# Recommendation tower: embedding lookups, pairwise dot products, three-layer perceptron

A Trainium2 kernel in raw Bass, and a series of changes to it. Each change is traced through the code, then its result is given.

The kernel fills `emb` for 512 samples in four tiles of 128: twelve tables are looked up with one-hot matmuls on a high and a low part of each table, and the other rows are gathered by DMA and turned by the tensor engine. For each tile, 128 small matmuls in the `gram` step write pairwise dot products into two `acc` banks, the vector engine transposes them into `pairs`, and a hand-built pattern picks 351 products per sample into `z`. The `pairs` step turns `z` into `zt`, and `bottom`, `l1`, `l2` and `l3` compute the top layers. The tensor, scalar and vector engines each walk the same list `ORDER`, and only semaphores order one engine against another. The `ring` tensor gives two PSUM banks in alternation to the steps listed in `USES`.

## The inputs

The reference program's inputs, by name, type and shape:

~~~text
r_bottom_output: float32 [512, 128]
ids: int32 [512, 26]
tbl_0: float32 [125000, 128]
tbl_1: float32 [1000, 128]
tbl_2: float32 [1000, 128]
tbl_3: float32 [12500, 128]
tbl_4: float32 [1000, 128]
tbl_5: float32 [12500, 128]
tbl_6: float32 [12500, 128]
tbl_7: float32 [12500, 128]
tbl_8: float32 [1250, 128]
tbl_9: float32 [12500, 128]
tbl_10: float32 [12500, 128]
tbl_11: float32 [12500, 128]
tbl_12: float32 [1250, 128]
tbl_13: float32 [1250, 128]
tbl_14: float32 [12500, 128]
tbl_15: float32 [1250, 128]
tbl_16: float32 [1000, 128]
tbl_17: float32 [1000, 128]
tbl_18: float32 [1000, 128]
tbl_19: float32 [1250, 128]
tbl_20: float32 [1000, 128]
tbl_21: float32 [1000, 128]
tbl_22: float32 [1250, 128]
tbl_23: float32 [1250, 128]
tbl_24: float32 [1000, 128]
tbl_25: float32 [1000, 128]
W_top1: float32 [479, 512]
b_top1: float32 [512]
W_top2: float32 [512, 256]
b_top2: float32 [256]
W_top3: float32 [256, 1]
~~~

## The kernel

This version passes the check below.

~~~python
from contextlib import ExitStack
import concourse.bass as bass
from concourse import mybir
F32 = mybir.dt.float32
F32R = mybir.dt.float32r
I32 = mybir.dt.int32
I16 = mybir.dt.int16
ALU = mybir.AluOpType
ACT = mybir.ActivationFunctionType
B = 512
D = 128
TABLES = 26
NF = TABLES + 1
LANES = 128
TILES = B // LANES
Q = 4
QP = 32
FP = 28
U = LANES // Q
LOOKED_UP = [1, 2, 4, 8, 16, 17, 18, 12, 20, 21, 24, 25]
LONG = [8, 12]
NL = len(LOOKED_UP)
GATHERED = [i for i in range(TABLES) if i not in LOOKED_UP]
NG = len(GATHERED)
SLOTS = [i + 1 for i in GATHERED + LOOKED_UP] + [0]
GROUP = 4
GROUPS = [range(a, min(a + GROUP, NG)) for a in range(0, NG, GROUP)]
TURNS = len(GROUPS)
FIRST_TILES = 3
KP = 125
KCS = (8, 10)
MAX_KC = max(KCS)
MAX_HALF = MAX_KC // 2
SPREAD = 112
DELTAS = NF // 2
ZG = 9
ZC = NF // ZG
ZK = ZG * DELTAS
H1, H2 = 512, 256
M1, M2 = H1 // 128, H2 // 128
UNIT = 16
UNITS = U // UNIT
BANKS = 2
GPS = 2
TOP = 4
LOOK = 4
WARM_UP = 3
WARM_ON = 2
OH_RING = 4
PARTS = 2
PART = B // PARTS
HL_RING = 2
LAST = TILES - 1
RAW_RING = 4
FIRST = 4
FAR_RING = 3
def group(t, g):
    slots = GROUPS[g]
    return range(slots[0], NG + 1) if g == TURNS - 1 and t >= FIRST_TILES else slots
def looked_up(j):
    return FIRST_TILES * LANES if j == 0 else B
def slot_of(j):
    return NG + j
def chunks(j):
    return KCS[1] if LOOKED_UP[j] in LONG else KCS[0]
def base_column(j):
    return 1 if LOOKED_UP[j] in LONG else 0
def work_order():
    order = []
    behind = {2: (0, 0), 3: (0, 1), 5: (0, 2), 6: (0, 3), 7: (1, 0), 8: (1, 1)}
    order += [("compare", 0, 0)]
    for j in range(NL - 2):
        order += [("compare", j + 1, 0), ("look", j, 0)]
        if j in behind:
            order.append(("turn", *behind[j]))
    order.append(("compare", NL - 1, 0))
    order += [("part", NL - 2, 0), ("part", NL - 2, 1), ("part", NL - 1, 0), ("part", NL - 1, 1), ("turn", 1, 2),
              ("bottom", 0, 0), ("turn", 1, 3), ("gram", 0), ("turn", 2, 0), ("part", NL - 2, 2), ("part", NL - 2, 3),
              ("part", NL - 1, 2), ("part", NL - 1, 3), ("pairs", 0), ("bottom", 0, 1), ("gram", 1), ("turn", 2, 1),
              ("l1", 0, 0), ("l1", 0, 1), ("turn", 2, 2), ("l1", 0, 2), ("l1", 0, 3), ("turn", 2, 3), ("pairs", 1),
              ("bottom", 1, 0), ("l2", 0), ("gram", 2), ("bottom", 1, 1), ("l1", 1, 0), ("l1", 1, 1), ("turn", 3, 0),
              ("l1", 1, 2), ("l1", 1, 3), ("pairs", 2), ("turn", 3, 1), ("l2", 1), ("bottom", 2, 0), ("bottom", 2, 1),
              ("l1", 2, 0), ("l1", 2, 1), ("turn", 3, 2), ("turn", 3, 3), ("bottom", 3, 0), ("gram", 3), ("l1", 2, 2),
              ("l1", 2, 3), ("l2", 2), ("pairs", 3), ("bottom", 3, 1), ("l1", 3, 0), ("l1", 3, 1), ("columns", 0),
              ("l1", 3, 2), ("l1", 3, 3), ("l2", 3, 0), ("l2", 3, 1), ("l3", 3)]
    order = [step if len(step) == 3 else (*step, 0) for step in order]
    return order
ORDER = work_order()
USES = [s for s in ORDER if s[0] in ("turn", "pairs", "l2", "columns", "l3")]
def bank(step, i, part=0):
    return USES.index((step, i, part)) % BANKS
def top_bank(n):
    return GPS + (n + 2) % TOP
def look_bank(j):
    return (j - NL + 2) % LOOK
def spread_bank(j):
    return LOOK + j if j < 2 else look_bank(j)
def part_bank(j, samples):
    return look_bank(j) + 2 * samples
def paired(j):
    return j % 2 == 1
def by_act(j):
    return 0 < j < NL - 2 and (paired(j) or j >= FIRST)
def act_made(j):
    return sum(by_act(i) for i in range(j + 1))
def turn_count(t, g):
    return TURNS * t + g + 1
def tower(nc, bottom, ids, ids_t, ids_16, tables, w1, b1, w2, b2, b2_row, w3, w3_row, out):
    ctx = ExitStack()
    with ctx:
        def sb(name, shape, dt=F32):
            return ctx.enter_context(nc.sbuf_tensor(name, shape, dt))
        def sem(name):
            return ctx.enter_context(nc.semaphore(name))
        with (nc.sbuf_tensor("ids_b", [128, NL - FIRST, B], I16) as ids_b, nc.sbuf_tensor("far", [KP, FAR_RING, B], F32) as far,
              nc.sbuf_tensor("away", [KP, B], F32) as away, nc.sbuf_tensor("idt_h", [NL, B], I16) as idt_h,
              nc.sbuf_tensor("idt_i", [NL, B], I32) as idt_i, nc.sbuf_tensor("idt", [128, B], F32R) as idt,
              nc.sbuf_tensor("pick", [128, FIRST], F32R) as pick):
            pass
        pairs = sb("pairs", [128, 2, NF - 1 + DELTAS, QP])
        zt = sb("zt", [ZK, 2, ZC, LANES])
        h1 = sb("h1", [128, 2, M1, LANES])
        h2 = sb("h2", [128, M2, LANES])
        biased = sb("biased", [128, H2])
        weighted = sb("weighted", [128, H2])
        z = sb("z", [128, NF * DELTAS])
        y = sb("y", [128, LAST])
        y_rows = sb("y_rows", [LAST, LANES])
        y_last = sb("y_last", [1, LANES])
        ids_sb = sb("ids_sb", [128, TILES * TABLES], I32)
        bot = sb("bot", [128, B])
        rows = sb("rows", [128, TILES, NG + 1, D])
        emb = sb("emb", [128, TILES, LANES, FP])
        raw = sb("raw", [KP, RAW_RING, MAX_KC * D])
        hi = sb("hi", [KP, HL_RING, MAX_KC * D], F32R)
        lo = sb("lo", [KP, HL_RING, MAX_KC * D], F32R)
        onehot = sb("onehot", [KP, OH_RING, MAX_HALF, B], F32R)
        row_i = sb("row_i", [KP, len(KCS)], I32)
        scrap = sb("scrap", [KP, 1])
        neg_row = sb("neg_row", [KP, len(KCS)])
        ident = sb("ident", [128, 128])
        w1z = sb("w1z", [ZK, ZC, H1])
        w1b = sb("w1b", [128, H1])
        w2_sb = sb("w2_sb", [128, M1, H2])
        w3_sb = sb("w3_sb", [128, M2])
        b1_sb = sb("b1_sb", [128, M1])
        b2_sb = sb("b2_sb", [128, M2])
        w3_rows = sb("w3_rows", [128, H2])
        b2_rows = sb("b2_rows", [128, H2])
        ring = ctx.enter_context(nc.psum_tensor("ring", [128, BANKS, 512], F32))
        acc = ctx.enter_context(nc.psum_tensor("acc", [128, GPS + TOP, 512], F32))
        ids_in = sem("ids_in")
        bot_in = sem("bot_in")
        w1z_in = sem("w1z_in")
        w2_in = sem("w2_in")
        w1b_in = sem("w1b_in")
        first_raw_in = sem("first_raw_in")
        raw_in = [sem(f"raw_in{k}") for k in range(RAW_RING)]
        rows_in = [[sem(f"rows_in{t}_{g}") for g in range(TURNS)] for t in range(TILES)]
        out_done = sem("out_done")
        ident_set = sem("ident_set")
        ones_set = sem("ones_set")
        row_set = sem("row_set")
        row_ready = sem("row_ready")
        hi_ready = sem("hi_ready")
        lo_ready = sem("lo_ready")
        idb_in = [sem(f"idb_in{k}") for k in range((NL - FIRST) // 2)]
        idt_in = sem("idt_in")
        idt_zero = sem("idt_zero")
        idt_ready = sem("idt_ready")
        idt_stored = sem("idt_stored")
        pick_ready = sem("pick_ready")
        first_ready = sem("first_ready")
        ids_spread = sem("ids_spread")
        far_ready = sem("far_ready")
        away_ready = sem("away_ready")
        oh_dve = sem("oh_dve")
        oh_first = sem("oh_first")
        oh_act = sem("oh_act")
        oh_late = sem("oh_late")
        oh_used = sem("oh_used")
        part_done = sem("part_done")
        emb_part = sem("emb_part")
        turned = sem("turned")
        emb_look = sem("emb_look")
        emb_bot = sem("emb_bot")
        emb_turned = sem("emb_turned")
        gram_done = sem("gram_done")
        pairs_ready = sem("pairs_ready")
        z_ready = sem("z_ready")
        pairs_done = sem("pairs_done")
        zt_ready = sem("zt_ready")
        l1_done = sem("l1_done")
        h1_ready = sem("h1_ready")
        l2_done = sem("l2_done")
        h2_act = sem("h2_act")
        h2_dve = sem("h2_dve")
        h2_biased = sem("h2_biased")
        y_ready = sem("y_ready")
        y_turned = sem("y_turned")
        y_copied = sem("y_copied")
        l3_done = sem("l3_done")
        y_last_ready = sem("y_last_ready")
        block = ctx.enter_context(nc.Block())
        @block.sync
        def _(sp):
            def load_rows(j, c0, c1, landed):
                table = tables[LOOKED_UP[j]].rearrange("(p k) d -> p (k d)", k=chunks(j))
                for p0, p1 in ((0, SPREAD), (SPREAD, KP)):
                    sp.dma_start(raw[p0:p1, j % RAW_RING, c0 * D:c1 * D],
                                 table[p0:p1, c0 * D:c1 * D]).then_inc(landed, 16)
            def load_ids(k):
                sp.dma_start(ids_b[:, 2 * k:2 * k + 2, :].rearrange("p j b -> p (j b)"),
                             ids_16[FIRST + 2 * k:FIRST + 2 * k + 2, :].rearrange("j b -> (j b)").unsqueeze(0)
                             .broadcast_to([128, 2 * B])).then_inc(idb_in[k], 16)
            sp.dma_start(idt_i[:], ids_t).then_inc(idt_in, 16)
            load_rows(0, 0, chunks(0) // 2, first_raw_in)
            load_rows(0, chunks(0) // 2, chunks(0), raw_in[0])
            load_rows(1, 0, chunks(1), raw_in[1])
            load_rows(2, 0, chunks(2), raw_in[2])
            load_rows(3, 0, chunks(3), raw_in[3])
            sp.wait_ge(idt_stored, 16)
            load_ids(0)
            for j in range(RAW_RING, NL):
                sp.wait_ge(lo_ready, 2 * (j - RAW_RING + 1))
                load_rows(j, 0, chunks(j), raw_in[j % RAW_RING])
                if j % 2 and (j - 3) // 2 < len(idb_in):
                    load_ids((j - 3) // 2)
                if j == NL // 2 - 2:
                    sp.dma_start(bot[:], bottom).then_inc(bot_in, 16)
            sp.wait_ge(oh_used, 2 * (NL - 4))
            sp.dma_start(w1b[:], w1[ZC * ZK:, :]).then_inc(w1b_in, 16)
            sp.dma_start(b1_sb[:], b1).then_inc(w1z_in, 16)
            sp.dma_start(b2_sb[:], b2).then_inc(w2_in, 16)
            sp.dma_start(w3_sb[:], w3).then_inc(w2_in, 16)
            sp.dma_start(b2_rows[:], b2_row.broadcast_to([128, H2])).then_inc(w2_in, 16)
            sp.dma_start(w3_rows[:], w3_row.broadcast_to([128, H2])).then_inc(w2_in, 16)
            sp.dma_start(w1z[:, 0, :], w1[0:ZK, :]).then_inc(w1z_in, 16)
            sp.wait_ge(oh_used, 2 * (NL - 3))
            for c in range(1, ZC):
                sp.dma_start(w1z[:, c, :], w1[c * ZK:(c + 1) * ZK, :]).then_inc(w1z_in, 16)
            sp.wait_ge(oh_used, 2 * (NL - 3) + 1)
            sp.dma_start(w2_sb[:], w2.rearrange("(c k) n -> k c n", c=M1)).then_inc(w2_in, 16)
            sp.wait_ge(y_copied, 1)
            sp.dma_start(out[0:LAST * LANES, :].rearrange("(t p) o -> t (p o)", p=LANES), y_rows[:]).then_inc(out_done, 16)
            sp.wait_ge(y_last_ready, 1)
            sp.dma_start(out[LAST * LANES:, :].rearrange("b o -> o b"), y_last[:]).then_inc(out_done, 16)
            sp.wait_ge(out_done, 16 * 2)
        @block.gpsimd
        def _(pool):
            for a, n in enumerate(KCS):
                nc.gpsimd.iota(row_i[:, a:a + 1], pattern=[[1, 1]], base=0, channel_multiplier=n).then_inc(row_set, 1)
            pool.wait_ge(ones_set, 1)
            nc.gpsimd.affine_select(out=ident[:], in_=ident[:], compare_op=ALU.is_equal, fill=0.0, base=0,
                                    pattern=[[-1, 128]], channel_multiplier=1).then_inc(ident_set, 1)
            pool.wait_ge(ids_in, 16)
            for t in range(TILES):
                for g in range(TURNS):
                    for slot in group(t, g):
                        table = (GATHERED + LOOKED_UP)[slot]
                        col = t * TABLES + table
                        nc.gpsimd.indirect_dma_start(
                            out=rows[:, t, slot, :], out_offset=None, in_=tables[table],
                            in_offset=bass.IndirectOffsetOnAxis(ap=ids_sb[:, col:col + 1], axis=0),
                        ).then_inc(rows_in[t][g], 16)
        @block.scalar
        def _(act):
            def split(j, half=0):
                if j >= HL_RING:
                    act.wait_ge(oh_used, 2 * (j - HL_RING + 1))
                if j == 0:
                    each = chunks(0) // 2 * D
                    act.wait_ge(raw_in[0] if half else first_raw_in, 32)
                    part = slice(half * each, (half + 1) * each)
                    nc.scalar.copy(hi[:, 0, part], raw[:, 0, part]).then_inc(hi_ready, 1)
                    return
                act.wait_ge(raw_in[j % RAW_RING], 32 * (j // RAW_RING + 1))
                nc.scalar.copy(hi[:, j % HL_RING, 0:chunks(j) * D], raw[:, j % RAW_RING, 0:chunks(j) * D]
                               ).then_inc(hi_ready, 2)
            def difference(j):
                if j < FIRST:
                    act.wait_ge(ids_spread, j + 1)
                    of = acc[0:KP, spread_bank(j), 0:looked_up(j)]
                else:
                    act.wait_ge(idb_in[(j - FIRST) // 2], 16)
                    of = ids_b[0:KP, j - FIRST, :]
                if j >= FAR_RING:
                    act.wait_ge(oh_dve, 2 * (j - FAR_RING + 1))
                c = base_column(j)
                nc.scalar.activation(far[:, j % FAR_RING, 0:looked_up(j)], of, ACT.Identity,
                                     bias=neg_row[:, c:c + 1]).then_inc(far_ready, 1)
            act.dma_start(ids_sb[:], ids).then_inc(ids_in, 16)
            act.wait_ge(row_ready, 1)
            nc.scalar.activation(scrap[:], neg_row[:, 0:1], ACT.Abs)
            for step, t, part in ORDER:
                if step == "compare":
                    if t == 0:
                        difference(0)
                        act.wait_ge(idt_ready, 1)
                        act.dma_start(ids_16, idt_h[:]).then_inc(idt_stored, 16)
                        split(0, 0)
                        difference(1)
                        split(0, 1)
                    elif t < HL_RING:
                        split(t)
                    if by_act(t):
                        if act_made(t) > 1:
                            act.wait_ge(oh_act, act_made(t) - 1)
                        act.wait_ge(far_ready, t + 1)
                        nc.scalar.activation(away[:], far[:, t % FAR_RING, :], ACT.Abs).then_inc(away_ready, 1)
                        act.wait_ge(away_ready, act_made(t))
                        n = 2 * t
                        if n >= OH_RING:
                            act.wait_ge(oh_used, n - OH_RING + 1)
                        nc.scalar.activation(onehot[:, n % OH_RING, 0, :], away[:], ACT.Relu,
                                             bias=1.0, scale=-1.0).then_inc(oh_act, 1)
                    if 0 < t < NL - 1:
                        difference(t + 1)
                elif step == "look":
                    if t + HL_RING < NL:
                        split(t + HL_RING)
                    if paired(t):
                        first, b = slot_of(t - 1), look_bank(t - 1)
                        act.wait_ge(oh_used, 2 * (t + 1))
                        tiles = FIRST_TILES if t == 1 else TILES
                        nc.scalar.copy(emb[:, 0:tiles, :, first:first + 2],
                                       acc[:, b:b + 2, 0:tiles * LANES].rearrange("d j (t p) -> d t p j", t=tiles)
                                       ).then_inc(emb_look, 1 if t == 1 else 2)
                        if t == 1:
                            nc.scalar.copy(emb[:, tiles:, :, first + 1],
                                           acc[:, b + 1, tiles * LANES:].rearrange("d (t p) -> d t p", p=LANES)
                                           ).then_inc(emb_look, 1)
                    if t == NL // 2:
                        act.wait_ge(bot_in, 16)
                        nc.scalar.copy(emb[:, :, :, NF - 1].rearrange("d t (u q) -> d t q u", q=Q),
                                       bot[:].rearrange("d (t q u) -> d t q u", t=TILES, q=Q)).then_inc(emb_bot, 1)
                elif step == "part":
                    samples, half = divmod(part, 2)
                    if (t, part) == (NL - 2, 1):
                        act.wait_ge(part_done, 1)
                        nc.scalar.copy(emb[:, 0:TILES // PARTS, :, slot_of(t)],
                                       acc[:, part_bank(t, 0), 0:PART].rearrange("d (t p) -> d t p", p=LANES)
                                       ).then_inc(emb_part, 1)
                    if (t, half) == (NL - 1, 1):
                        if samples == 0:
                            act.wait_ge(part_done, 2)
                            for i in range(TILES // PARTS):
                                nc.scalar.copy(emb[:, i, :, slot_of(t)],
                                               acc[:, part_bank(t, 0), i * LANES:(i + 1) * LANES]).then_inc(emb_part, 1)
                            continue
                        first, b = slot_of(NL - 2), part_bank(NL - 2, samples)
                        act.wait_ge(part_done, samples + 2)
                        nc.scalar.copy(emb[:, samples * TILES // PARTS:(samples + 1) * TILES // PARTS, :, first:first + 2],
                                       acc[:, b:b + 2, 0:PART].rearrange("d j (t p) -> d t p j", p=LANES)
                                       ).then_inc(emb_part, 1)
                elif step == "turn":
                    act.wait_ge(turned, turn_count(t, part))
                    b = bank(step, t, part)
                    slots = group(t, part)
                    n = len(slots)
                    nc.scalar.copy(emb[:, t, :, slots[0]:slots[0] + n],
                                   ring[:, b, 0:n * LANES].rearrange("d (p f) -> d p f", f=n)
                                   ).then_inc(emb_turned, 1)
                elif step == "pairs":
                    if t >= 2:
                        act.wait_ge(l1_done, 2 * (t - 1))
                    act.wait_ge(pairs_done, t + 1)
                    b = bank(step, t)
                    nc.scalar.copy(zt[:, t % 2, :, :], ring[0:ZK, b, 0:ZC * LANES].rearrange("k (c p) -> k c p", c=ZC)
                                   ).then_inc(zt_ready, 1)
                elif step == "l1":
                    if t == 0:
                        act.wait_ge(w1z_in, 16 * (ZC + 1))
                    if t >= 2:
                        act.wait_ge(l2_done, t - 1)
                    half, m = divmod(part, M1 // 2)
                    if m == 0:
                        continue
                    act.wait_ge(l1_done, 2 * t + half + 1)
                    for n in range(M1 // 2):
                        m = M1 // 2 * half + n
                        nc.scalar.activation(h1[:, t % 2, m, :], acc[:, top_bank(2 * t + half), n * LANES:(n + 1) * LANES],
                                             ACT.Relu, bias=b1_sb[:, m:m + 1]).then_inc(h1_ready, 1)
                elif step == "l2" and (t, part) == (LAST, 0):
                    b = bank(step, t, part)
                    act.wait_ge(w2_in, 16 * 5)
                    act.wait_ge(l2_done, LAST + 1)
                    nc.scalar.activation(h2[:, 0, :], ring[:, b, 0:LANES], ACT.Relu,
                                         bias=b2_sb[:, 0:1]).then_inc(h2_act, 1)
                elif step == "columns":
                    act.wait_ge(y_turned, 1)
                    nc.scalar.copy(y_rows[:], ring[0:LAST, bank(step, t), 0:LANES]).then_inc(y_copied, 1)
                elif step == "l3":
                    act.wait_ge(l3_done, 1)
                    nc.scalar.copy(y_last[:], ring[0:1, bank(step, t), 0:LANES]).then_inc(y_last_ready, 1)
        @block.vector
        def _(dve):
            nc.vector.memset(ident[:], 1.0).then_inc(ones_set, 1)
            nc.vector.memset(idt[:].bitcast(F32), 0.0).then_inc(idt_zero, 1)
            dve.wait_ge(row_set, len(KCS))
            nc.vector.tensor_scalar(neg_row[:], row_i[:], -1.0, None, ALU.mult).then_inc(row_ready, 1)
            dve.wait_ge(ident_set, 1)
            nc.vector.tensor_copy(pick[:], ident[:, 0:FIRST]).then_inc(pick_ready, 1)
            dve.wait_ge(idt_in, 16)
            dve.wait_ge(idt_zero, 1)
            nc.vector.tensor_copy(idt[0:NL, :], idt_i[:]).then_inc(first_ready, 1)
            nc.vector.tensor_copy(idt_h[:], idt_i[:]).then_inc(idt_ready, 1)
            def rest(t, half):
                start, end = half * chunks(t) // 2 * D, (half + 1) * chunks(t) // 2 * D
                dve.wait_ge(hi_ready, 2 * t + half + 1)
                if t >= HL_RING:
                    dve.wait_ge(oh_used, 2 * (t - HL_RING + 1))
                nc.vector.tensor_tensor(lo[:, t % HL_RING, start:end], raw[:, t % RAW_RING, start:end],
                                        hi[:, t % HL_RING, start:end].bitcast(F32),
                                        ALU.subtract).then_inc(lo_ready, 1)
            for step, t, part in ORDER:
                if step == "compare":
                    dve.wait_ge(far_ready, t + 1)
                    for half in range(2):
                        n = 2 * t + half
                        if n >= OH_RING:
                            dve.wait_ge(oh_used, n - OH_RING + 1)
                        for k in range(1 if by_act(t) and half == 0 else 0, chunks(t) // 2):
                            c = half * chunks(t) // 2 + k
                            of = slice(0, looked_up(t) if t < NL - 2 else PART)
                            ins = nc.vector.tensor_scalar(onehot[:, n % OH_RING, k, of], far[:, t % FAR_RING, of], float(c),
                                                          None, ALU.is_equal)
                            if n == 0 and k < chunks(t) // 2 - 1:
                                ins.then_inc(oh_first, 1)
                        ins.then_inc(oh_dve, 1)
                        rest(t, half)
                    if t == NL - 1:
                        for n in range(2 * (NL - 2), 2 * NL):
                            j, half = divmod(n, 2)
                            for k in range(chunks(j) // 2):
                                c = half * chunks(j) // 2 + k
                                ins = nc.vector.tensor_scalar(onehot[:, n % OH_RING, k, PART:], far[:, j % FAR_RING, PART:],
                                                              float(c), None, ALU.is_equal)
                            ins.then_inc(oh_late, 1)
                elif step == "gram":
                    if t >= 2:
                        dve.wait_ge(z_ready, t - 1)
                    dve.wait_ge(gram_done, UNITS * (t + 1))
                    grams = acc[:, 0:UNITS, 0:UNIT * NF].rearrange("p n (u g) -> p g n u", g=NF)
                    nc.vector.transpose(pairs[:, t % 2, 0:NF - 1, :].rearrange("p g (n u) -> p g n u", n=UNITS),
                                        grams[:, 1:NF]).then_inc(pairs_ready, 1)
                    nc.vector.transpose(pairs[:, t % 2, NF - 1:, :].rearrange("p g (n u) -> p g n u", n=UNITS),
                                        grams[:, 0:DELTAS]).then_inc(pairs_ready, 1)
                    dve.wait_ge(pairs_ready, 2 * (t + 1))
                    if t:
                        dve.wait_ge(pairs_done, t)
                    start = pairs[:, t % 2, 0, 0:1]
                    picked = bass.AP(start.tensor, start.offset, [list(start.ap[0]), [QP + 1, NF], [QP, DELTAS]])
                    nc.vector.tensor_copy(z[:].rearrange("p (g e) -> p g e", g=NF), picked).then_inc(z_ready, 1)
                elif step == "l2" and t < LAST:
                    if t == 0:
                        dve.wait_ge(w2_in, 16 * 5)
                    if t:
                        dve.wait_ge(y_ready, t)
                    dve.wait_ge(l2_done, t + 1)
                    nc.vector.tensor_tensor(biased[:], ring[:, bank(step, t), 0:H2], b2_rows[:],
                                            ALU.add).then_inc(h2_biased, 1)
                    dve.wait_ge(h2_biased, t + 1)
                    nc.vector.scalar_tensor_tensor(weighted[:], biased[:], 0.0, w3_rows[:], ALU.max, ALU.mult,
                                                   accum_out=y[:, t:t + 1]).then_inc(y_ready, 1)
                elif step == "l2" and part == 1:
                    dve.wait_ge(l2_done, LAST + 2)
                    nc.vector.tensor_scalar(h2[:, 1, :], ring[:, bank(step, t, 1), 0:LANES],
                                            b2_sb[:, 1:2], 0.0, ALU.add, ALU.max).then_inc(h2_dve, 1)
        @block.tensor
        def _(pe):
            def wait_emptied(step, t, part=0):
                n = USES.index((step, t, part))
                if n < BANKS:
                    return
                was, i, g = USES[n - BANKS]
                if was == "turn":
                    pe.wait_ge(emb_turned, turn_count(i, g))
                elif was == "pairs":
                    pe.wait_ge(zt_ready, i + 1)
                elif was == "l2" and i < LAST:
                    pe.wait_ge(h2_biased, i + 1)
                elif was == "l2":
                    pe.wait_ge(h2_dve if g else h2_act, 1)
                elif was == "columns":
                    pe.wait_ge(y_copied, 1)
            def warm(count):
                for n in range(count):
                    nc.tensor.matmul(acc[:, look_bank(0), 0:LANES], ident[:], ident[:], start=True, stop=True)
            pe.wait_ge(ident_set, 1)
            warm(WARM_UP)
            for step, t, part in ORDER:
                b = bank(step, t, part) if step in ("turn", "pairs", "l2", "columns", "l3") else None
                if step == "compare":
                    if t > 0:
                        continue
                    pe.wait_ge(pick_ready, 1)
                    pe.wait_ge(first_ready, 1)
                    for n in range(FIRST):
                        nc.tensor.matmul(acc[:, spread_bank(n), 0:looked_up(n)], pick[:, n:n + 1].broadcast_to([128, 128]),
                                         idt[:, 0:looked_up(n)], start=True, stop=True).then_inc(ids_spread, 1)
                    warm(WARM_ON)
                elif step == "look":
                    if t >= LOOK:
                        pe.wait_ge(emb_look, (t - LOOK) // 2 * 2 + 2)
                    for half in range(2):
                        n = 2 * t + half
                        if n > 0:
                            pe.wait_ge(oh_dve, n + 1)
                        pe.wait_ge(hi_ready, n + 1)
                        for part_of in (hi, lo):
                            if part_of is lo:
                                pe.wait_ge(lo_ready, n + 1)
                            each = chunks(t) // 2
                            for i in range(each):
                                if n == 0 and part_of is hi:
                                    if i < each - 1:
                                        pe.wait_ge(oh_first, i + 1)
                                    else:
                                        pe.wait_ge(oh_dve, 1)
                                k = (i + 1) % each if half == 0 and by_act(t) else i
                                c = each * half + k
                                if part_of is hi and c == 0 and by_act(t):
                                    pe.wait_ge(oh_act, act_made(t))
                                mm = nc.tensor.matmul(acc[:, look_bank(t), 0:looked_up(t)], part_of[:, t % HL_RING, c * D:(c + 1) * D],
                                                      onehot[:, n % OH_RING, k, 0:looked_up(t)],
                                                      start=(half == 0 and i == 0 and part_of is hi),
                                                      stop=(half == 1 and i == each - 1 and part_of is lo))
                        mm.then_inc(oh_used, 1)
                elif step == "part":
                    samples, half = divmod(part, 2)
                    b = part_bank(t, samples)
                    if half == 0:
                        pe.wait_ge(emb_look, NL - 4 + 2 * samples)
                    n = 2 * t + half
                    if samples == 0:
                        pe.wait_ge(oh_dve, n + 1)
                        pe.wait_ge(hi_ready, n + 1)
                    else:
                        pe.wait_ge(oh_late, n - 2 * (NL - 2) + 1)
                    each = chunks(t) // 2
                    for part_of in (hi, lo):
                        if samples == 0 and part_of is lo:
                            pe.wait_ge(lo_ready, n + 1)
                        for i in range(each):
                            k = (i + 1) % each if half == 0 and by_act(t) else i
                            c = each * half + k
                            if samples == 0 and part_of is hi and c == 0 and by_act(t):
                                pe.wait_ge(oh_act, act_made(t))
                            mm = nc.tensor.matmul(acc[:, b, 0:PART], part_of[:, t % HL_RING, c * D:(c + 1) * D],
                                                  onehot[:, n % OH_RING, k, samples * PART:(samples + 1) * PART],
                                                  start=(half == 0 and i == 0 and part_of is hi),
                                                  stop=(half == 1 and i == each - 1 and part_of is lo))
                    if (t, half) == (NL - 1, 1) or (t, part) == (NL - 2, 1):
                        mm.then_inc(part_done, 1)
                elif step == "turn":
                    wait_emptied(step, t, part)
                    slots = group(t, part)
                    pe.wait_ge(rows_in[t][part], 16 * len(slots))
                    turn = ring[:, b, 0:len(slots) * LANES].rearrange("d (p f) -> d p f", f=len(slots))
                    for n, slot in enumerate(slots):
                        mm = nc.tensor.transpose(turn[:, :, n], rows[:, t, slot, :],
                                                 ident[:])
                    mm.then_inc(turned, 1)
                elif step == "gram":
                    if t == 0:
                        pe.wait_ge(emb_bot, 1)
                    pe.wait_ge(emb_part, t + 2 if t < TILES // PARTS else 4)
                    pe.wait_ge(emb_turned, turn_count(t, TURNS - 1))
                    for k in range(U):
                        unit, at = divmod(k, UNIT)
                        if t == 0 and k == UNIT:
                            pe.wait_ge(emb_part, 3)
                        if t and k == 0:
                            pe.wait_ge(pairs_ready, 2 * t)
                        for q in range(Q):
                            one = emb[:, t, Q * k + q, 0:NF]
                            mm = nc.tensor.matmul(acc[QP * q:QP * q + NF, unit, at * NF:(at + 1) * NF],
                                                  one, one, start=True, stop=True)
                        if at == UNIT - 1:
                            mm.then_inc(gram_done, 1)
                elif step == "pairs":
                    wait_emptied(step, t)
                    pe.wait_ge(z_ready, t + 1)
                    for c in range(ZC):
                        mm = nc.tensor.transpose(ring[0:ZK, b, c * LANES:(c + 1) * LANES],
                                                 z[:, c * ZK:(c + 1) * ZK], ident[:])
                    mm.then_inc(pairs_done, 1)
                elif step == "bottom":
                    n = 2 * t + part
                    if n == 0:
                        pe.wait_ge(w1b_in, 16)
                    if n == 2:
                        pe.wait_ge(emb_part, 4)
                    if n >= TOP:
                        pe.wait_ge(h1_ready, M1 // 2 * (n - TOP + 1))
                    for m in range(M1 // 2):
                        c = M1 // 2 * part + m
                        nc.tensor.matmul(acc[:, top_bank(n), m * LANES:(m + 1) * LANES], w1b[:, c * 128:(c + 1) * 128],
                                         bot[:, t * LANES:(t + 1) * LANES], start=(m == 0), stop=False)
                elif step == "l1":
                    half, m = divmod(part, M1 // 2)
                    if part == 0:
                        pe.wait_ge(zt_ready, t + 1)
                    if t == 0 and part == 0:
                        pe.wait_ge(w1z_in, 16 * (ZC + 1))
                    for c in range(ZC):
                        mm = nc.tensor.matmul(acc[:, top_bank(2 * t + half), m * LANES:(m + 1) * LANES],
                                              w1z[:, c, part * 128:(part + 1) * 128], zt[:, t % 2, c, :],
                                              start=False, stop=(m == M1 // 2 - 1 and c == ZC - 1))
                    if part % 2:
                        mm.then_inc(l1_done, 1)
                elif step == "l2" and t < LAST:
                    wait_emptied(step, t)
                    if t == 0:
                        pe.wait_ge(w2_in, 16 * 5)
                    for k in range(M1):
                        pe.wait_ge(h1_ready, M1 * t + k + 1)
                        mm = nc.tensor.matmul(ring[:, b, 0:H2], h1[:, t % 2, k, :], w2_sb[:, k, :], start=(k == 0),
                                              stop=(k == M1 - 1))
                    mm.then_inc(l2_done, 1)
                elif step == "l2":
                    if part == 0:
                        wait_emptied(step, t, 0)
                        wait_emptied(step, t, 1)
                        turns = [(0, 0), (1, 0), (0, 1), (1, 1), (2, 0), (3, 0)]
                    else:
                        turns = [(2, 1), (3, 1)]
                    for k, m in turns:
                        if m == 0:
                            pe.wait_ge(h1_ready, M1 * t + k + 1)
                        mm = nc.tensor.matmul(ring[:, bank(step, t, m), 0:LANES], w2_sb[:, k, m * 128:(m + 1) * 128],
                                              h1[:, t % 2, k, :], start=(k == 0), stop=(k == M1 - 1))
                    mm.then_inc(l2_done, 1)
                elif step == "columns":
                    wait_emptied(step, t)
                    pe.wait_ge(y_ready, LAST)
                    nc.tensor.transpose(ring[0:LAST, b, 0:LANES], y[:], ident[:]).then_inc(y_turned, 1)
                elif step == "l3":
                    wait_emptied(step, t)
                    for k in range(M2):
                        pe.wait_ge(h2_dve if k else h2_act, 1)
                        mm = nc.tensor.matmul(ring[0:1, b, 0:LANES], w3_sb[:, k:k + 1], h2[:, k, :],
                                              start=(k == 0), stop=(k == M2 - 1))
                    mm.then_inc(l3_done, 1)
def pair_rows():
    rows = []
    for g in range(NF):
        for delta in range(1, DELTAS + 1):
            i, j = sorted((SLOTS[g], SLOTS[(g + delta) % NF]))
            rows.append(i * (2 * NF - i - 1) // 2 + j - i - 1)
    return rows
def kernel(**inputs):
    import numpy as np
    import concourse.bacc as bacc
    from concourse.bass_utils import run_bass_kernel_spmd
    nc = bacc.Bacc("TRN2", target_bir_lowering=False, num_devices=1)
    arrays = {}
    def given(name, array):
        array = np.ascontiguousarray(array)
        arrays[name] = array
        return nc.dram_tensor(name, array.shape, mybir.dt.from_np(array.dtype), kind="ExternalInput").ap()
    w1 = np.asarray(inputs["W_top1"])
    order = pair_rows() + list(range(NF * DELTAS, w1.shape[0]))
    ids = np.asarray(inputs["ids"]).reshape(TILES, Q, U, TABLES).transpose(0, 2, 1, 3).reshape(TILES, LANES, TABLES)
    bottom_d = given("bottom_t", np.asarray(inputs["r_bottom_output"]).T)
    ids_d = given("ids", ids.transpose(1, 0, 2).reshape(LANES, TILES * TABLES))
    ids_t_d = given("ids_t", ids.reshape(B, TABLES).T[LOOKED_UP])
    ids_16_d = nc.dram_tensor("ids_16", (NL, B), I16, kind="Internal").ap()
    tables_d = [given(f"tbl_{i}", inputs[f"tbl_{i}"]) for i in range(TABLES)]
    w1_d = given("w1", w1[order])
    b1_d = given("b1", np.asarray(inputs["b_top1"]).reshape(M1, 128).T)
    w2_d = given("w2", inputs["W_top2"])
    b2_d = given("b2", np.asarray(inputs["b_top2"]).reshape(M2, 128).T)
    b2_row_d = given("b2_row", np.asarray(inputs["b_top2"]).reshape(1, H2))
    w3_row_d = given("w3_row", np.asarray(inputs["W_top3"]).reshape(1, H2))
    w3_d = given("w3", np.asarray(inputs["W_top3"]).reshape(M2, 128).T)
    out_d = nc.dram_tensor("out", (B, 1), F32, kind="ExternalOutput").ap()
    tower(nc, bottom_d, ids_d, ids_t_d, ids_16_d, tables_d, w1_d, b1_d, w2_d, b2_d, b2_row_d, w3_d, w3_row_d, out_d)
    return run_bass_kernel_spmd(nc, [arrays], core_ids=[0]).results[0]["out"]
~~~

## The check

Each version is built for the chip and then run in the instruction-level simulator with its race detector on. The run must end, and the outputs must be finite and agree with the reference within bounds. A version can fail by a data race (a PSUM bank conflict among them), a semaphore race, a deadlock, NaN or inf, wrong values, a read of memory that it has not written, or a refusal by the build. The simulator fills memory that was never written with NaN and refuses most reads of bytes that still belong to an earlier tile.

## Change 1, to the kernel above

~~~diff
--- before.py
+++ after.py
@@ -74,16 +74,17 @@
         if j in behind:
             order.append(("turn", *behind[j]))
     order.append(("compare", NL - 1, 0))
-    order += [("part", NL - 2, 0), ("part", NL - 2, 1), ("part", NL - 1, 0), ("part", NL - 1, 1), ("turn", 1, 2),
-              ("bottom", 0, 0), ("turn", 1, 3), ("gram", 0), ("turn", 2, 0), ("part", NL - 2, 2), ("part", NL - 2, 3),
-              ("part", NL - 1, 2), ("part", NL - 1, 3), ("pairs", 0), ("bottom", 0, 1), ("gram", 1), ("turn", 2, 1),
-              ("l1", 0, 0), ("l1", 0, 1), ("turn", 2, 2), ("l1", 0, 2), ("l1", 0, 3), ("turn", 2, 3), ("pairs", 1),
-              ("bottom", 1, 0), ("l2", 0), ("gram", 2), ("bottom", 1, 1), ("l1", 1, 0), ("l1", 1, 1), ("turn", 3, 0),
-              ("l1", 1, 2), ("l1", 1, 3), ("pairs", 2), ("turn", 3, 1), ("l2", 1), ("bottom", 2, 0), ("bottom", 2, 1),
-              ("l1", 2, 0), ("l1", 2, 1), ("turn", 3, 2), ("turn", 3, 3), ("bottom", 3, 0), ("gram", 3), ("l1", 2, 2),
-              ("l1", 2, 3), ("l2", 2), ("pairs", 3), ("bottom", 3, 1), ("l1", 3, 0), ("l1", 3, 1), ("columns", 0),
-              ("l1", 3, 2), ("l1", 3, 3), ("l2", 3, 0), ("l2", 3, 1), ("l3", 3)]
-    order = [step if len(step) == 3 else (*step, 0) for step in order]
+    order += [("part", NL - 2, 0), ("turn", 1, 2), ("part", NL - 2, 1), ("part", NL - 1, 0), ("turn", 1, 3),
+              ("part", NL - 1, 1), ("bottom", 0, 0), ("bottom", 0, 1), ("gram", 0, (0, 12)), ("turn", 2, 0),
+              ("part", NL - 2, 2), ("part", NL - 2, 3), ("gram", 0, (12, 32)), ("turn", 2, 1), ("part", NL - 1, 2),
+              ("part", NL - 1, 3), ("gram", 1, (0, 12)), ("pairs", 0, 0), ("bottom", 1, 0), ("turn", 2, 2), ("l1", 0, 0),
+              ("l1", 0, 1), ("gram", 1, (12, 32)), ("bottom", 1, 1), ("l1", 0, 2), ("l1", 0, 3), ("turn", 2, 3),
+              ("l2", 0, 0), ("pairs", 1, 0), ("gram", 2, (0, 12)), ("turn", 3, 0), ("l1", 1, 0), ("bottom", 2, 0),
+              ("gram", 2, (12, 16)), ("turn", 3, 1), ("l1", 1, 1), ("l1", 1, 2), ("gram", 2, (16, 32)), ("l1", 1, 3),
+              ("l2", 1, 0), ("turn", 3, 2), ("bottom", 2, 1), ("turn", 3, 3), ("pairs", 2, 0), ("gram", 3, (0, 20)),
+              ("l1", 2, 0), ("l1", 2, 1), ("l1", 2, 2), ("gram", 3, (20, 32)), ("l1", 2, 3), ("l2", 2, 0),
+              ("pairs", 3, 0), ("bottom", 3, 0), ("bottom", 3, 1), ("l1", 3, 0), ("l1", 3, 1), ("l1", 3, 2),
+              ("l1", 3, 3), ("l2", 3, 0), ("l2", 3, 1), ("columns", 0, 0), ("l3", 3, 0)]
     return order
 ORDER = work_order()
 USES = [s for s in ORDER if s[0] in ("turn", "pairs", "l2", "columns", "l3")]
@@ -438,6 +439,8 @@
                                                               float(c), None, ALU.is_equal)
                             ins.then_inc(oh_late, 1)
                 elif step == "gram":
+                    if part[1] != U:
+                        continue
                     if t >= 2:
                         dve.wait_ge(z_ready, t - 1)
                     dve.wait_ge(gram_done, UNITS * (t + 1))
@@ -563,16 +566,18 @@
                                                  ident[:])
                     mm.then_inc(turned, 1)
                 elif step == "gram":
-                    if t == 0:
-                        pe.wait_ge(emb_bot, 1)
-                    pe.wait_ge(emb_part, t + 2 if t < TILES // PARTS else 4)
-                    pe.wait_ge(emb_turned, turn_count(t, TURNS - 1))
-                    for k in range(U):
+                    start, end = part
+                    if start == 0:
+                        if t == 0:
+                            pe.wait_ge(emb_bot, 1)
+                        else:
+                            pe.wait_ge(pairs_ready, 2 * t)
+                        pe.wait_ge(emb_part, t + 2 if t < TILES // PARTS else 4)
+                        pe.wait_ge(emb_turned, turn_count(t, TURNS - 1))
+                    for k in range(start, end):
                         unit, at = divmod(k, UNIT)
                         if t == 0 and k == UNIT:
                             pe.wait_ge(emb_part, 3)
-                        if t and k == 0:
-                            pe.wait_ge(pairs_ready, 2 * t)
                         for q in range(Q):
                             one = emb[:, t, Q * k + q, 0:NF]
                             mm = nc.tensor.matmul(acc[QP * q:QP * q + NF, unit, at * NF:(at + 1) * NF],
~~~

The change rewrites the tail of `ORDER`, splits each `gram` step into ranges of samples, and moves the `pairs_ready` wait to the range that starts at 0. Two things are to be checked: whether every wait on `tensor`, `scalar` and `vector` is met by steps placed earlier in the new `ORDER`, and whether both `acc` banks of gram `t - 1` are read before any range of gram `t` overwrites them.

The scalar engine brings `emb_part` to 3 at `("part", NL - 1, 1)` and to 4 at `("part", NL - 1, 3)`. Gram 0 wants 2, then 3 at `k == UNIT`; gram 1 wants 3; bottom (1, 0) and grams 2 and 3 want 4; all stand later. Turns (1, 3), (2, 3) and (3, 3) precede grams 1, 2 and 3. Bottoms 4 to 7 want `h1_ready` 2, 4, 6 and 8, made at l1 (0, 1), (0, 3), (1, 1) and (1, 3), all earlier. `wait_emptied` looks two places back in `USES`, at a step whose reader acts in that same earlier step. The vector engine acts only on the range ending at 32, when `k` 15 and 31 have raised `gram_done` to `2 * (t + 1)`; pairs `t - 1` precedes that range. The other waits of the new tail, such as `z_ready`, `zt_ready`, `l1_done`, `l2_done`, `y_ready` and the l2 waits on `h1_ready`, are raised in an earlier step, by the tensor engine in the same step, by the vector engine's own earlier instructions in that step (`h2_biased`, and `pairs_ready` in gram), or by DMAs that wait for no step of the tail, so every wait is met.

Each transpose of gram `t - 1` reads `acc[:, 0:UNITS, ...]`, both banks, and adds one to `pairs_ready`. The range with `start == 0` waits for `2 * t`, so both have completed. Ranges starting at 12, 16 or 20 follow that wait on the same queue.

Verdict: it passes the check.

Result: the version passed the check.

## Change 2, to the kernel above

~~~diff
--- before.py
+++ after.py
@@ -571,8 +571,6 @@
                         unit, at = divmod(k, UNIT)
                         if t == 0 and k == UNIT:
                             pe.wait_ge(emb_part, 3)
-                        if t and k == 0:
-                            pe.wait_ge(pairs_ready, 2 * t)
                         for q in range(Q):
                             one = emb[:, t, Q * k + q, 0:NF]
                             mm = nc.tensor.matmul(acc[QP * q:QP * q + NF, unit, at * NF:(at + 1) * NF],
~~~

The change deletes the tensor engine's wait on `pairs_ready` before the first matmul of each `gram` step after the first. Two things are to be checked: whether both transposes of gram `t - 1` have read `acc` before gram `t` writes the same banks, and whether `ORDER` places a `pairs` step with its `z_ready` wait between each two consecutive `gram` steps.

Gram `t - 1` leaves its products in `acc` banks 0 and 1. Two transposes read them, through `grams[:, 1:NF]` and `grams[:, 0:DELTAS]`, and each adds one to `pairs_ready`. In the same step the vector engine waits for `2 * (t + 1)`, which is `2 * t` in gram `t - 1`, before it issues the `tensor_copy` that increments `z_ready`. So `z_ready` at `t` carries the completion of both reads of both banks.

`ORDER` holds `("gram", 0)`, `("pairs", 0)`, `("gram", 1)`, `("pairs", 1)`, `("gram", 2)`, `("pairs", 2)`, `("gram", 3)` in that sequence, with other steps between. In pairs `t - 1` the tensor engine executes `pe.wait_ge(z_ready, t + 1)`, which asks for `t`. The first matmul of gram `t` lies behind that wait in the engine's stream. For gram 1 the count is 1, for gram 2 it is 2, for gram 3 it is 3. The deleted wait asked for completions that these counts already include, so the banks are still overwritten only after both reads.

Verdict: it passes the check.

Result: the version passed the check.

## Change 3, to the kernel above

~~~diff
--- before.py
+++ after.py
@@ -449,7 +449,7 @@
                     dve.wait_ge(pairs_ready, 2 * (t + 1))
                     if t:
                         dve.wait_ge(pairs_done, t)
-                    start = pairs[:, t % 2, 0, 0:1]
+                    start = pairs[:, 0, 0:1]
                     picked = bass.AP(start.tensor, start.offset, [list(start.ap[0]), [QP + 1, NF], [QP, DELTAS]])
                     nc.vector.tensor_copy(z[:].rearrange("p (g e) -> p g e", g=NF), picked).then_inc(z_ready, 1)
                 elif step == "l2" and t < LAST:
~~~

The change takes the start of the hand-built pattern `picked` from `pairs[:, 0, 0:1]` instead of `pairs[:, t % 2, 0, 0:1]`. Two things are to be checked: whether `picked` reads, for every `t`, the half of `pairs` that the transposes of the same step wrote, and whether `start.offset` and `start.ap[0]` still describe the first element and partition step of the four-dimensional `pairs`.

The transposes of step `t` still write `pairs[:, t % 2, 0:NF - 1, :]` and `pairs[:, t % 2, NF - 1:, :]`: half 0 for `t` = 0 and 2, half 1 for `t` = 1 and 3. The new `start` fixes the second index at 0. The largest index `picked` adds is 26 * 33 + 12 * 32 = 1242, below the 39 * 32 = 1248 elements of a half, so every `t` reads half 0. At `t` = 1 that half holds the products of gram 0; at `t` = 3 those of gram 2.

`pairs` keeps its four dimensions, so `pairs[:, 0, 0:1]` still begins at the first element of half 0, and `start.ap[0]` is still the partition step. The pattern is legal and lands on written data. Its reads are also ordered: gram 2 rewrites half 0 only after `gram_done` 6, and those matmuls follow the `z_ready` 2 wait of pairs 1. No race arises. Instead `z` for samples 128 to 255 and 384 to 511 carries the previous tile's dot products, while `bottom` adds their own features, and their outputs are wrong.

Verdict: it gives wrong values.

Result: the version gave wrong values.

~~~text
output 0 (512, 1): relative error 2.551e-01 (under 2e-2 is asked for); farthest at (135, 0): 0.2503739595413208 for 0.019528038799762726
~~~
